# A change to a kernel

A Trainium2 kernel in Tile for eight cores. Each change is traced through the code before it is run; then its result is given, and at the end why.

## The inputs

From the reference program:

~~~python
kernel_name = 'mk_metaformer_d1_conv_nhwc768_r4_41262d'
~~~

The reference program's inputs, by name, type and shape, before any split over the cores:

~~~text
x: bfloat16 [4, 32, 32, 192]
L0_conv_Wq: bfloat16 [192, 192]
L0_conv_bq: bfloat16 [192]
L0_conv_Wk: bfloat16 [192, 192]
L0_conv_bk: bfloat16 [192]
L0_conv_Wv: bfloat16 [192, 192]
L0_conv_bv: bfloat16 [192]
L0_conv_Wp: bfloat16 [192, 192]
L0_conv_bp: bfloat16 [192]
L0_conv_rel_h: bfloat16 [63, 16]
L0_conv_rel_w: bfloat16 [63, 16]
L0_ffn_w1: bfloat16 [768, 192]
L0_ffn_b1: bfloat16 [768]
L0_ffn_alpha_w1: bfloat16 [768]
L0_ffn_alpha_a1: bfloat16 [192]
L0_ffn_w2: bfloat16 [192, 768]
L0_ffn_b2: bfloat16 [192]
L0_ffn_alpha_w2: bfloat16 [192]
L0_ffn_alpha_a2: bfloat16 [768]
~~~

## The kernel

This version passes the check below.

~~~python
import concourse.bass as bass
from concourse import mybir
F32 = mybir.dt.float32
BF = mybir.dt.bfloat16
I8 = mybir.dt.int8
I32 = mybir.dt.int32
ACT = mybir.ActivationFunctionType
OP = mybir.AluOpType
AX = mybir.AxisListType
ET = mybir.EngineType
def input_shard_spec():
    return {"x": (("core_a", "core_b"), None, None, None)}
def win(ap, dims):
    return bass.AP(ap.tensor, ap.offset, [list(ap.ap[0])] + [list(d) for d in dims])
def kernel(tc, ins, outs):
    nc = tc.nc
    pe, dve, act, pool = nc.tensor, nc.vector, nc.scalar, nc.gpsimd
    from contextlib import ExitStack
    with ExitStack() as es:
        sb = es.enter_context(tc.tile_pool(name="sb", bufs=1))
        wk = es.enter_context(tc.tile_pool(name="wk", bufs=2))
        pp = es.enter_context(tc.tile_pool(name="pp", bufs=8))
        psS = es.enter_context(tc.tile_pool(name="psS", bufs=2, space=bass.MemoryType.PSUM))
        psM = es.enter_context(tc.tile_pool(name="psM", bufs=1, space=bass.MemoryType.PSUM))
        Mb = psM.tile([128, 512], F32, name="Mb")
        Obf = psM.tile([128, 512], F32, name="Ob")
        Ob = Obf[:, :].rearrange("p (i n) -> p i n", i=2)
        def S_tile(shape=(128, 3, 512), dt=F32):
            return psS.tile(list(shape), dt, name="S", tag="S")
        def M_view(rows, dt, *dims):
            n = 1
            for d in dims:
                n *= d
            v = Mb[0:rows, :] if dt == F32 else Mb[0:rows, :].bitcast(dt)
            names = "abc"[:len(dims)]
            return v[:, 0:n].rearrange(f"p ({' '.join(names)}) -> p {' '.join(names)}", **dict(zip(names, dims)))
        es.enter_context(tc.manual_schedule(engines={ET.PE, ET.Activation, ET.DVE}))
        xin = ins["x"].rearrange("b h w c -> (b h w) c")
        x = sb.tile([128, 8, 192], BF, name="x")
        xv = xin.rearrange("(p j) c -> p j c", j=8)
        nc.sync.dma_start(out=x[:, 0:4, :], in_=xv[:, 0:4, :])
        nc.scalar.dma_start(out=x[:, 4:8, :], in_=xv[:, 4:8, :])
        act.preload_act_table_set("natural_log_exp_and_others")
        def cload(name, shape, src, eng=nc.sync):
            t = sb.tile(shape, BF, name=name)
            eng.dma_start(out=t[:], in_=src)
            return t
        wq_s = cload("wq_s", [96, 2, 192], ins["L0_conv_Wq"].rearrange("(k p) n -> p k n", p=96))
        rel_s = sb.tile([63, 2, 16], BF, name="rel_s")
        nc.sync.dma_start(out=rel_s[:, 0, :], in_=ins["L0_conv_rel_w"][:, :])
        nc.sync.dma_start(out=rel_s[:, 1, :], in_=ins["L0_conv_rel_h"][:, :])
        wk_s = cload("wk_s", [96, 2, 192], ins["L0_conv_Wk"].rearrange("(k p) n -> p k n", p=96))
        ppid = nc.tensor.partition_id()
        phalf = pe.snap((ppid % 2) * 512)
        poff = pe.snap(16 - (ppid % 2) * 16)
        warm = sb.tile([128, 512], BF, name="warm")
        dve.memset(warm[:].bitcast(I32), 0)
        wqp = sb.tile([128, 2, 12, 32], BF, name="wqp")
        wkp = sb.tile([128, 2, 12, 32], BF, name="wkp")
        wv = sb.tile([128, 2, 192], BF, name="wv")
        dve.memset(wqp[:].bitcast(I32), 0)
        nc.sync.dma_start(out=wqp[96:97, 1, :, 0:16], in_=ins["L0_conv_bq"].rearrange("(o h c) -> o h c", o=1, c=16))
        nc.sync.dma_start(out=wv[0:96], in_=ins["L0_conv_Wv"].rearrange("(k p) n -> p k n", p=96))
        nc.sync.dma_start(out=wv[96:97, 1, :], in_=ins["L0_conv_bv"][None, :])
        io = sb.tile([128, 128], I32, name="io")
        pool.iota(io[:], [[1, 128]], base=128, channel_multiplier=-1)
        ioj = sb.tile([63, 63], I32, name="ioj")
        pool.iota(ioj[:], [[1, 63]], base=0, channel_multiplier=1)
        pool.memset(wkp[:].bitcast(I32), 0)
        rhw = sb.tile([63, 2, 4, 128], BF, name="rhw")
        pool.memset(rhw[:].bitcast(I32), 0)
        xnT = sb.tile([128, 2, 1024], BF, name="xnT")
        ident = sb.tile([128, 128], BF, name="ident")
        dve.tensor_single_scalar(ident[:], io[:], 128.0, OP.is_equal)
        j62 = sb.tile([63, 63], BF, name="j62")
        dve.tensor_single_scalar(j62[:], ioj[:], 62.0, OP.is_equal)
        io2 = sb.tile([128, 128], I32, name="io2")
        dve.tensor_single_scalar(io2[:], io[:], 31, OP.bitwise_and)
        i32t = sb.tile([128, 128], BF, name="i32t")
        dve.tensor_single_scalar(i32t[:], io2[:], 0.0, OP.is_equal)
        ohT = sb.tile([128, 32, 32], BF, name="ohT")
        dve.tensor_copy(ohT[:], i32t[:, 0:32].unsqueeze(2).to_broadcast([128, 32, 32]))
        eps6 = sb.tile([128, 1], F32, name="eps6")
        dve.memset(eps6[:], 1e-6)
        eps5 = sb.tile([128, 1], F32, name="eps5")
        dve.memset(eps5[:], 1e-5)
        pool.memset(xnT[96:97, 1, :].bitcast(I32), 0x3F803F80)
        spid = nc.sync.partition_id()
        shalf = spid % 2
        xo = sb.tile([128, 2, 2, 192], BF, name="xo")
        nc.sync.dma_start(out=xo[:], in_=xin[bass.ds(shalf * 512, 512), :].rearrange("(c p j) n -> p c j n", c=2, j=2))
        w1 = cload("w1", [128, 6, 192], ins["L0_ffn_w1"].rearrange("(p k) c -> p k c", k=6))
        w2 = cload("w2", [96, 2, 768], ins["L0_ffn_w2"].rearrange("(p k) n -> p k n", k=2))
        aw1 = cload("aw1", [128, 6], ins["L0_ffn_alpha_w1"].rearrange("(p k) -> p k", k=6))
        b1 = cload("b1", [128, 6], ins["L0_ffn_b1"].rearrange("(p k) -> p k", k=6))
        aw2 = cload("aw2", [96, 2], ins["L0_ffn_alpha_w2"].rearrange("(p k) -> p k", k=2))
        def bload(name, n):
            return cload(name, [128, n], ins[name][None, :].to_broadcast([128, n]))
        wp = sb.tile([128, 3, 192], BF, name="wp")
        pool.memset(wp[:].bitcast(I32), 0)
        for h in range(4):
            nc.sync.dma_start(out=wp[32 * h:32 * h + 16, :, :],
                              in_=ins["L0_conv_Wp"].rearrange("(g h c) n -> h c g n", h=4, c=16)[h])
        bp = bload("L0_conv_bp", 192)
        b2 = bload("L0_ffn_b2", 192)
        aw2b = bload("L0_ffn_alpha_w2", 192)
        aa1 = bload("L0_ffn_alpha_a1", 192)
        aa2 = bload("L0_ffn_alpha_a2", 768)
        def warmup(n, w=512):
            for i in range(n):
                pe.matmul(Obf[:, 0:w], lhsT=warm[:, 0:128], rhs=warm[:, 0:w], start=True, stop=True)
        warmup(10)
        for h in range(4):
            pool.tensor_copy(rhw[:, :, h, 32 * h:32 * h + 16], rel_s[:])
        pool.tensor_copy(wqp[0:96, :, :, 0:16], wq_s[:].rearrange("p k (h c) -> p k h c", c=16))
        pool.tensor_copy(wkp[0:96, :, :, 0:16], wk_s[:].rearrange("p k (h c) -> p k h c", c=16))
        trw = sb.tile([128, 4, 64], BF, name="trw")
        trh = sb.tile([128, 4, 48], BF, name="trh")
        wbw = sb.tile([128, 32, 128], BF, name="wbw")
        wbh = sb.tile([128, 16, 128], BF, name="wbh")
        def rel_tables():
            tw = Mb[:, 0:256].rearrange("p (h a) -> p h a", a=64)
            th = Mb[:, 256:448].rearrange("p (h a) -> p h a", a=48)
            for h in range(4):
                pe.matmul(tw[:, h, 0:63], lhsT=rhw[:, 0, h, :], rhs=j62[:], start=True, stop=True)
            for h in range(4):
                pe.matmul(th[:, h, 0:47], lhsT=rhw[:, 1, h, :], rhs=j62[:, bass.ds(poff, 47)], start=True, stop=True)
            act.copy(trh[:, :, 0:47], th[:, :, 0:47])
            act.copy(trw[:, :, 0:63], tw[:, :, 0:63])
            for h in range(4):
                pool.tensor_copy(wbh[:, :, 32 * h:32 * h + 32], win(trh[:, h, 0:1], [[1, 16], [1, 32]]))
        def rel_windows(h):
            dve.tensor_copy(wbw[:, :, 32 * h:32 * h + 32], win(trw[:, h, 0:1], [[1, 32], [1, 32]]))
        def ln_tiles(n, name):
            return (sb.tile([128, n, 6], F32, name="st" + name), sb.tile([128, n, 2], F32, name="mv" + name),
                    sb.tile([128, 3, n], F32, name="rn" + name))
        def ln_stats(L, src, js):
            for j in js:
                dve.bn_stats(L[0][:, j, :], src(j))
            for j in js:
                dve.bn_aggr(L[1][:, j, :], L[0][:, j:j + 1, :])
        def ln_rstd(L, eps):
            act.activation(L[2][:, 0], L[1][:, :, 1], ACT.Ln, bias=eps[:])
            act.activation(L[2][:, 1], L[2][:, 0], ACT.Exp, scale=-0.5)
        def ln_shift(L, extra=None):
            rs, nb = L[2][:, 1], L[2][:, 2]
            if extra is not None:
                dve.tensor_scalar(rs, rs, extra, None, OP.mult)
            dve.scalar_tensor_tensor(nb, L[1][:, :, 0], -1.0, rs, OP.mult, OP.mult)
            return rs, nb
        xn = sb.tile([128, 8, 192], BF, name="xn")
        xnTv = xnT[0:96].rearrange("c k (p j) -> c k j p", j=8)
        LA = [ln_tiles(4, f"a{q}") for q in range(2)]
        def norm_x(q, jj, eng):
            rs, nb = LA[q][2][:, 1], LA[q][2][:, 2]
            j = 4 * q + jj
            if eng is act:
                act.activation(xn[:, j, :], x[:, j, :], ACT.Identity, bias=nb[:, jj:jj + 1], scale=rs[:, jj:jj + 1])
            else:
                dve.tensor_scalar(xn[:, j, :], x[:, j, :], rs[:, jj:jj + 1], nb[:, jj:jj + 1], OP.mult, OP.add)
        def transpose_x(tp, q, jj):
            for k in range(2):
                pe.transpose(tp[:, k, jj, :], xn[:, 4 * q + jj, 96 * k:96 * k + 96], ident[:])
        ln_stats(LA[0], lambda j: x[:, j, :], range(4))
        ln_rstd(LA[0], eps6)
        rel_tables()
        ln_stats(LA[1], lambda j: x[:, 4 + j, :], range(2))
        ln_shift(LA[0])
        tp0 = S_tile([96, 2, 4, 128], BF)
        for jj in range(2):
            norm_x(0, jj, dve)
        norm_x(0, 3, act)
        ln_stats(LA[1], lambda j: x[:, 4 + j, :], range(2, 4))
        ln_rstd(LA[1], eps6)
        norm_x(0, 2, dve)
        ln_shift(LA[1])
        for jj in range(4):
            transpose_x(tp0, 0, jj)
            warmup(1)
        for jj in range(3):
            norm_x(1, jj, dve)
        norm_x(1, 3, act)
        rel_windows(0)
        rel_windows(1)
        tp1 = S_tile([96, 2, 4, 128], BF)
        act.copy(xnTv[:, 0, 0:4, :], tp0[:, 0])
        for jj in range(4):
            transpose_x(tp1, 1, jj)
            warmup(1)
        dve.tensor_copy(xnTv[:, 1, 0:4, :], tp0[:, 1])
        rel_windows(2)
        rel_windows(3)
        act.copy(xnTv[:, 0, 4:8, :], tp1[:, 0])
        dve.tensor_copy(xnTv[:, 1, 4:8, :], tp1[:, 1])
        KA = (96, 97)
        qg = sb.tile([128, 3, 512], BF, name="qg")
        kg = sb.tile([128, 3, 1024], BF, name="kg")
        vp = sb.tile([128, 8, 12, 32], BF, name="vp")
        qh = sb.tile([128, 3, 512], BF, name="qh")
        qw = sb.tile([128, 3, 512], BF, name="qw")
        pool.memset(vp[:, :, :, 16:32], 1.0)
        qga = qg[:].rearrange("p g (a w) -> p g a w", w=32)
        qwa = qw[:].rearrange("p g (a w) -> p g w a", w=32)
        def mm_q(ps, g):
            for k in range(2):
                pe.matmul(ps, lhsT=wqp[0:KA[k], k, 4 * g:4 * g + 4, :],
                          rhs=xnT[0:KA[k], k, bass.ds(phalf, 512)], start=k == 0, stop=k == 1)
        def mm_k(ps, g, i):
            for k in range(2):
                pe.matmul(ps, lhsT=wkp[0:96, k, 4 * g:4 * g + 4, :], rhs=xnT[0:96, k, 512 * i:512 * i + 512],
                          start=k == 0, stop=k == 1)
        def mm_h(ps, g):
            v = ps.rearrange("p (a w) -> p a w", w=32)
            for a in range(16):
                pe.matmul(v[:, a, :], lhsT=wbh[:, 15 - a, :], rhs=qga[:, g, a, :], start=True, stop=True)
        def mm_w(ps, g):
            v = ps.rearrange("p (w a) -> p w a", a=16)
            for w in range(32):
                pe.matmul(v[:, w, :], lhsT=wbw[:, 31 - w, :], rhs=qga[:, g, :, w], start=True, stop=True)
        def mm_v(ps, b):
            for i in range(2):
                for k in range(2):
                    pe.matmul(ps[:, 192 * i:192 * i + 192], lhsT=xnT[0:KA[k], k, 128 * (b + i):128 * (b + i) + 128],
                              rhs=wv[0:KA[k], k, :], start=k == 0, stop=k == 1)
        def out_w(g, ps):
            dve.tensor_copy(qwa[:, g], ps.rearrange("p (w a) -> p w a", a=16))
        def out_v(b, ps):
            dve.tensor_copy(vp[:, b:b + 2, :, 0:16], ps[:, 0:384].rearrange("p (b h c) -> p b h c", b=2, c=16))
        s0 = S_tile()
        s1 = S_tile()
        mm_q(s0[:, 0, :], 0)
        mm_k(s1[:, 0, :], 0, 0)
        mm_k(s1[:, 1, :], 0, 1)
        dve.tensor_copy(qg[:, 0], s0[:, 0])
        act.mul(kg[:, 0, 0:512], s1[:, 0], 0.25)
        mm_h(s0[:, 1, :], 0)
        mm_w(s0[:, 2, :], 0)
        act.copy(qh[:, 0], s0[:, 1])
        out_w(0, s0[:, 2])
        mm_v(s1[:, 2, :], 0)
        mm_v(Mb, 2)
        mm_v(Obf, 4)
        act.mul(kg[:, 0, 512:1024], s1[:, 1], 0.25)
        out_v(0, s1[:, 2])
        out_v(2, Mb)
        out_v(4, Obf)
        def job_q(g):
            mm_q(Mb[:, :], g)
            dve.tensor_copy(qg[:, g], Mb[:, :])
        def job_k(g, i):
            mm_k(Mb[:, :], g, i)
            dve.tensor_scalar(kg[:, g, 512 * i:512 * i + 512], Mb[:, :], 0.25, None, OP.mult)
        def job_h(g):
            mm_h(Mb, g)
            dve.tensor_copy(qh[:, g], Mb[:, :])
        def job_w(g):
            mm_w(Mb, g)
            out_w(g, Mb)
        def job_v(b):
            mm_v(Mb, b)
            out_v(b, Mb)
        W = {}
        def prep_scalars():
            a1 = sb.tile([128, 4], F32, name="a1")
            dve.tensor_reduce(a1[:, 0:1], aa1[:], AX.X, OP.add)
            dve.tensor_reduce(a1[:, 1:2], aa2[:], AX.X, OP.add)
            dve.tensor_scalar(a1[:, 0:1], a1[:, 0:1], 1.0 / 192, None, OP.mult)
            dve.tensor_scalar(a1[:, 1:2], a1[:, 1:2], 1.0 / 768, None, OP.mult)
            dve.reciprocal(a1[:, 2:4], a1[:, 0:2])
            a1m, a2m, W["ia1"], W["ia2"] = (a1[:, i:i + 1] for i in range(4))
            W["s1"] = sb.tile([128, 6], F32, name="s1")
            dve.tensor_scalar(W["s1"][:], aw1[:], a1m, None, OP.mult)
            W["b1"] = sb.tile([128, 6], F32, name="b1f")
            dve.tensor_copy(W["b1"][:], b1[:])
            W["gam"] = sb.tile([128, 192], F32, name="gam")
            dve.tensor_scalar(W["gam"][:], aw2b[:], a2m, None, OP.mult)
            lim = sb.tile([128, 4], F32, name="lim")
            dve.tensor_scalar(lim[:, 0:1], W["ia2"], 10.0, None, OP.mult)
            dve.tensor_scalar(lim[:, 1:2], W["ia2"], -10.0, None, OP.mult)
            dve.tensor_tensor(lim[:, 2:3], lim[:, 0:1], lim[:, 1:2], OP.max)
            dve.tensor_tensor(lim[:, 3:4], lim[:, 0:1], lim[:, 1:2], OP.min)
            dve.tensor_scalar(lim[:, 0:1], lim[:, 2:3], 7.0, None, OP.min)
            W["hi"] = lim[:, 0:1]
            lo8 = sb.tile([128, 1], I8, name="lo8")
            dve.tensor_scalar(lo8[:], lim[:, 3:4], -8.0, None, OP.max)
            dve.tensor_copy(lim[:, 1:2], lo8[:])
            W["lo"] = lim[:, 1:2]
            W["iaw1"] = sb.tile([128, 6], F32, name="iaw1")
            dve.reciprocal(W["iaw1"][:], aw1[:])
            W["iaw2"] = sb.tile([96, 2], F32, name="iaw2")
            dve.reciprocal(W["iaw2"][:], aw2[:])
            W["xr"] = sb.tile([128, 2, 2, 192], F32, name="xr")
            pool.tensor_tensor(W["xr"][:], xo[:], bp[:].unsqueeze(1).unsqueeze(1).to_broadcast([128, 2, 2, 192]), OP.add)
        w18 = sb.tile([128, 6, 192], I8, name="w18")
        wq1 = sb.tile([128, 6, 192], BF, name="wq1")
        w28 = sb.tile([96, 2, 768], I8, name="w28")
        wq2 = sb.tile([96, 2, 768], BF, name="wq2")
        wq1T = sb.tile([96, 2, 6, 128], BF, name="wq1T")
        wq2T = sb.tile([128, 6, 192], BF, name="wq2T")
        wq2v = wq2[:].rearrange("p c (h k) -> p c k h", k=6)
        wq2Tv = wq2T[:].rearrange("p k (d c) -> p c k d", c=2)
        def prep_w1(i):
            for k in (3 * i, 3 * i + 1, 3 * i + 2):
                dve.tensor_scalar(w18[:, k], w1[:, k], W["iaw1"][:, k:k + 1], None, OP.mult)
            dve.tensor_scalar(wq1[:, 3 * i:3 * i + 3], w18[:, 3 * i:3 * i + 3], 7.0, -8.0, OP.min, OP.max)
        def prep_w2(c):
            dve.tensor_scalar(w28[:, c], w2[:, c], W["iaw2"][:, c:c + 1], None, OP.mult)
            dve.tensor_scalar(wq2[:, c], w28[:, c], 7.0, -8.0, OP.min, OP.max)
        def job_w1t(c):
            m = M_view(96, BF, 6, 128)
            for k in range(6):
                pe.transpose(m[:, k, :], wq1[:, k, 96 * c:96 * c + 96], ident[:])
            dve.tensor_copy(wq1T[:, c], m)
        def job_w2t(c):
            m = M_view(128, BF, 6, 96)
            for k in range(6):
                pe.transpose(m[:, k, :], wq2v[:, c, k, :], ident[0:96, 0:96])
            dve.tensor_copy(wq2Tv[:, c], m)
        on = sb.tile([128, 3, 512], BF, name="on")
        onv = on[:].rearrange("p g (c t j) -> p g c j t", c=2, j=2)
        t_ = sb.tile([128, 2, 2, 192], F32, name="t_")
        tb = sb.tile([128, 2, 2, 192], F32, name="tb")
        xq8 = sb.tile([128, 2, 2, 192], I8, name="xq8")
        xq = sb.tile([128, 2, 2, 192], BF, name="xq")
        xqT = sb.tile([96, 2, 2, 256], BF, name="xqT")
        hq = sb.tile([128, 2, 6, 256], BF, name="hq")
        yo = sb.tile([128, 2, 2, 192], BF, name="yo")
        yf = sb.tile([128, 2, 2, 192], F32, name="yf")
        LB = [ln_tiles(2, f"b{c}") for c in range(2)]
        def tail_proj(c):
            m = M_view(128, F32, 2, 192)
            for j in range(2):
                for g in range(3):
                    pe.matmul(m[:, j], lhsT=onv[:, g, c, j, :], rhs=wp[:, g, :], start=g == 0, stop=g == 2)
            for j in range(2):
                dve.tensor_tensor(t_[:, c, j], m[:, j], W["xr"][:, c, j], OP.add)
            pool.tensor_tensor(tb[:, c], t_[:, c], b2[:].unsqueeze(1).to_broadcast([128, 2, 192]), OP.add)
            ln_stats(LB[c], lambda j: t_[:, c, j, :], range(2))
        def tail_rstd(c):
            ln_rstd(LB[c], eps5)
        def tail_quant(c):
            rs, nb = ln_shift(LB[c], W["ia1"])
            for j in range(2):
                dve.tensor_scalar(xq8[:, c, j], t_[:, c, j], rs[:, j:j + 1], nb[:, j:j + 1], OP.mult, OP.add)
                dve.tensor_scalar(xq[:, c, j], xq8[:, c, j], 7.0, -8.0, OP.min, OP.max)
        def tail_xqT(c):
            m = M_view(96, BF, 2, 2, 128)
            for j in range(2):
                for k in range(2):
                    pe.transpose(m[:, k, j, :], xq[:, c, j, 96 * k:96 * k + 96], ident[:])
            dve.tensor_copy(xqT[:, c].rearrange("p k (j t) -> p k j t", j=2), m)
        def tail_ffn1(c):
            s = S_tile([128, 6, 256])
            for k in range(6):
                for i in range(2):
                    pe.matmul(s[:, k, :], lhsT=wq1T[:, i, k, :], rhs=xqT[:, c, i], start=i == 0, stop=i == 1)
            act.preload_act_table_set("gelu_and_others")
            for k in range(6):
                gl = wk.tile([128, 256], F32, name="gl")
                act.activation(gl[:], s[:, k, :], ACT.Gelu, bias=W["b1"][:, k:k + 1], scale=W["s1"][:, k:k + 1])
                g8 = wk.tile([128, 256], I8, name="g8")
                dve.tensor_scalar(g8[:], gl[:], W["ia2"], W["hi"], OP.mult, OP.min)
                dve.tensor_scalar(hq[:, c, k], g8[:], W["lo"], None, OP.max)
            if c == 0:
                act.preload_act_table_set("natural_log_exp_and_others")
        def tail_ffn2(c):
            m = M_view(128, F32, 2, 192)
            for k in range(6):
                for j in range(2):
                    pe.matmul(m[:, j], lhsT=hq[:, c, k, 128 * j:128 * j + 128], rhs=wq2T[:, k, :],
                              start=k == 0 and j == 0, stop=k == 5 and j == 1)
            for j in range(2):
                dve.tensor_tensor(yf[:, c, j], m[:, j], W["gam"][:], OP.mult)
                dve.tensor_tensor(yo[:, c, j], yf[:, c, j], tb[:, c, j], OP.add)
        every = [sb.tile([128, 8, 384], BF, name=f"every{c}") for c in range(2)]
        ov = outs[0].rearrange("b h w c -> (b h w c)").rearrange("(r c p f) -> c p r f", r=8, c=2, p=128)
        def tail_gather(c):
            with tc.collective(replica_groups=[list(range(8))], shared_outs=[every[c][:]], sems=1) as cc:
                (recv,) = cc.sems
                cc.remote_dma_broadcast_einops(every[c][:], yo[:, c].rearrange("p j c -> p (j c)"), remote_sem=recv,
                                               repeat="R p f -> S p R f")
                cc.wait_inc(recv, 16, acquire=[every[c][:]])
            if c == 0:
                nc.sync.dma_start(out=ov[c], in_=every[c][:])
            else:
                nc.sync.dma_start(out=ov[c, :, 0:4], in_=every[c][:, 0:4])
                nc.scalar.dma_start(out=ov[c, :, 4:8], in_=every[c][:, 4:8])
        seq = [(c, g, b2_, h) for c in range(2) for g in range(3) for b2_ in range(4) for h in range(4)]
        tiles = [seq[3 * i:3 * i + 3] for i in range(32)]
        quads = [(c, g, b2_) for c in range(2) for g in range(3) for b2_ in range(4)]
        O, P = {}, {}
        def scores(t):
            s = S_tile()
            def each():
                for sub in range(2):
                    for i, (c, g, bb, h) in enumerate(tiles[t]):
                        yield (s[:, i, 256 * sub:256 * sub + 256], slice(32 * h, 32 * h + 32), g, 2 * bb + sub,
                               slice(256 * c, 256 * c + 256), sub)
            for o, r, g, b, q, sub in each():
                pe.matmul(o, lhsT=kg[r, g, 128 * b:128 * b + 128], rhs=qg[r, g, q], start=sub == 0, stop=False)
            for o, r, g, b, q, sub in each():
                pe.matmul(o, lhsT=ohT[r, 4 * b:4 * b + 4, :], rhs=qh[r, g, q],
                          start=False, stop=False)
            for o, r, g, b, q, sub in each():
                pe.matmul(o, lhsT=i32t[r, :], rhs=qw[r, g, q], start=False, stop=sub == 1)
            p = pp.tile([128, 3, 512], BF, name="P", tag="P")
            act.activation(p[:], s[:], ACT.Exp)
            for i, job in enumerate(tiles[t]):
                P[job] = p[:, i, :]
        def av(quad):
            c, g, bb = quad
            if bb == 0:
                O[c, g] = Ob[:, (3 * c + g) % 2, :]
            for sub in range(2):
                for h in range(4):
                    pe.matmul(O[c, g][32 * h:32 * h + 32], lhsT=vp[:, 2 * bb + sub, 4 * g + h, :],
                              rhs=P[c, g, bb, h][:, 256 * sub:256 * sub + 256],
                              start=bb == 0 and sub == 0, stop=bb == 3 and sub == 1)
            if bb == 3:
                normalise(c, g)
        def normalise(c, g):
            l = wk.tile([128, 256], F32, name="l")
            dve.stream_shuffle(l[:], O[c, g], [16] * 32)
            r = wk.tile([128, 256], F32, name="r")
            if (c, g) != (1, 2):
                dve.reciprocal(r[:], l[:])
            else:
                act.activation(r[:], l[:], ACT.Ln)
                act.activation(r[:], r[:], ACT.Exp, scale=-1.0)
            dve.tensor_tensor(on[:, g, 256 * c:256 * c + 256], O[c, g], r[:], OP.mult)
        plan = {
            0: [(job_v, 6)], 1: [(job_q, 1)], 2: [(job_k, 1, 0)], 3: [(job_w, 1)], 4: [(job_h, 1)], 5: [(job_k, 1, 1)],
            6: [(job_q, 2)], 7: [(job_k, 2, 0)], 8: [(job_w, 2)], 9: [(job_h, 2)], 10: [(job_k, 2, 1), (prep_scalars,)],
            11: [(prep_w1, 0)], 12: [(prep_w1, 1)], 13: [(job_w1t, 0), (prep_w2, 0)], 14: [(job_w1t, 1), (prep_w2, 1)],
            15: [(job_w2t, 0)], 16: [(job_w2t, 1)],
            21: [(tail_proj, 0)], 23: [(tail_rstd, 0), (tail_quant, 0)], 25: [(tail_xqT, 0)], 26: [(tail_ffn1, 0)],
            30: [(tail_ffn2, 0), (tail_gather, 0)],
        }
        nq = 0
        for t in range(32):
            scores(t)
            if t % 2 == 1:
                while nq < 24 and 4 * nq + 3 < 3 * (t - 1):
                    av(quads[nq])
                    nq += 1
            for f, *a in plan.get(t, ()):
                f(*a)
        while nq < 24:
            av(quads[nq])
            nq += 1
        tail_proj(1)
        tail_rstd(1)
        tail_quant(1)
        tail_xqT(1)
        tail_ffn1(1)
        tail_ffn2(1)
        tail_gather(1)
~~~

## The check

Each version is built for the chip and then run in the instruction-level simulator with its race detector on. The run must end, and the outputs must be finite and agree with the reference within bounds. A version can fail by a data race, a semaphore race, a deadlock, NaN or inf, wrong values, a read of memory that it has not written, or a refusal by the build. The simulator fills memory that was never written with NaN and refuses most reads of bytes that still belong to an earlier tile. Tile gives a tile its slot at its first write; tiles of one tag take their slots in the order in which the code first writes them, while other ready work may be reordered; a deadlock over slots is found when the kernel is built. The race detector takes semaphore waits and drains, with what follows from them, as order. Queue order serves between TensorE's matmuls and transposes, except in the row-tile case below; on another engine it does not order a compute instruction's write after an earlier compute instruction's read, whatever the distance. It also counts as data races, when nothing orders them, two engines on one PSUM bank and 32-partition quadrant, reads included; two matmuls from different row tiles of one tiling mode into one bank and quadrant; and two Pool instructions in which different Q7 cores both read or both write the same 16 partitions, the cores being counted from each operand's start partition. A wait on an engine's compute instruction covers its earlier compute instructions. Most reads of SBUF or PSUM bytes last written under another tensor's name are refused, padding included.

## Change 1, to the kernel above

~~~diff
--- before.py
+++ after.py
@@ -20,13 +20,9 @@
         sb = es.enter_context(tc.tile_pool(name="sb", bufs=1))
         wk = es.enter_context(tc.tile_pool(name="wk", bufs=2))
         pp = es.enter_context(tc.tile_pool(name="pp", bufs=8))
-        psS = es.enter_context(tc.tile_pool(name="psS", bufs=2, space=bass.MemoryType.PSUM))
         psM = es.enter_context(tc.tile_pool(name="psM", bufs=1, space=bass.MemoryType.PSUM))
         Mb = psM.tile([128, 512], F32, name="Mb")
-        Obf = psM.tile([128, 512], F32, name="Ob")
-        Ob = Obf[:, :].rearrange("p (i n) -> p i n", i=2)
-        def S_tile(shape=(128, 3, 512), dt=F32):
-            return psS.tile(list(shape), dt, name="S", tag="S")
+        Ob = psM.tile([128, 512], F32, name="Ob")
         def M_view(rows, dt, *dims):
             n = 1
             for d in dims:
@@ -59,9 +55,10 @@
         wkp = sb.tile([128, 2, 12, 32], BF, name="wkp")
         wv = sb.tile([128, 2, 192], BF, name="wv")
         dve.memset(wqp[:].bitcast(I32), 0)
-        nc.sync.dma_start(out=wqp[96:97, 1, :, 0:16], in_=ins["L0_conv_bq"].rearrange("(o h c) -> o h c", o=1, c=16))
+        nc.sync.dma_start(out=wqp[112:113, 1, :, 0:16], in_=ins["L0_conv_bq"].rearrange("(o h c) -> o h c", o=1, c=16))
+        dve.memset(wv[96:128, 1, :].bitcast(I32), 0)
         nc.sync.dma_start(out=wv[0:96], in_=ins["L0_conv_Wv"].rearrange("(k p) n -> p k n", p=96))
-        nc.sync.dma_start(out=wv[96:97, 1, :], in_=ins["L0_conv_bv"][None, :])
+        nc.sync.dma_start(out=wv[112:113, 1, :], in_=ins["L0_conv_bv"][None, :])
         io = sb.tile([128, 128], I32, name="io")
         pool.iota(io[:], [[1, 128]], base=128, channel_multiplier=-1)
         ioj = sb.tile([63, 63], I32, name="ioj")
@@ -78,13 +75,17 @@
         dve.tensor_single_scalar(io2[:], io[:], 31, OP.bitwise_and)
         i32t = sb.tile([128, 128], BF, name="i32t")
         dve.tensor_single_scalar(i32t[:], io2[:], 0.0, OP.is_equal)
-        ohT = sb.tile([128, 32, 32], BF, name="ohT")
-        dve.tensor_copy(ohT[:], i32t[:, 0:32].unsqueeze(2).to_broadcast([128, 32, 32]))
+        wbh = sb.tile([128, 32, 4, 32], BF, name="wbh")
+        idv = ident[:].rearrange("p (h c) -> p h c", c=32)[:, :, 0:16].unsqueeze(1).to_broadcast([128, 16, 4, 16])
+        dve.tensor_copy(wbh[:, 0:16, :, 0:16], idv)
+        e112 = sb.tile([128, 1], F32, name="e112")
+        dve.tensor_copy(e112[:], ident[:, 112:113])
+        xc = xnT[96:128, 1, :].rearrange("p (r a w) -> p r a w", r=2, a=16)
+        idk = ident[96:128, 96:112]
         eps6 = sb.tile([128, 1], F32, name="eps6")
         dve.memset(eps6[:], 1e-6)
         eps5 = sb.tile([128, 1], F32, name="eps5")
         dve.memset(eps5[:], 1e-5)
-        pool.memset(xnT[96:97, 1, :].bitcast(I32), 0x3F803F80)
         spid = nc.sync.partition_id()
         shalf = spid % 2
         xo = sb.tile([128, 2, 2, 192], BF, name="xo")
@@ -106,21 +107,27 @@
         aw2b = bload("L0_ffn_alpha_w2", 192)
         aa1 = bload("L0_ffn_alpha_a1", 192)
         aa2 = bload("L0_ffn_alpha_a2", 768)
+        psP = tc.tile_pool(name="psP", bufs=1, space=bass.MemoryType.PSUM)
+        pP = psP.__enter__()
+        def P_tile(i, shape=(128, 512), dt=F32):
+            return pP.tile(list(shape), dt, name=f"P{i}", tag=f"P{i}")
         def warmup(n, w=512):
             for i in range(n):
-                pe.matmul(Obf[:, 0:w], lhsT=warm[:, 0:128], rhs=warm[:, 0:w], start=True, stop=True)
+                pe.matmul(Ob[:, 0:w], lhsT=warm[:, 0:128], rhs=warm[:, 0:w], start=True, stop=True)
         warmup(10)
         for h in range(4):
             pool.tensor_copy(rhw[:, :, h, 32 * h:32 * h + 16], rel_s[:])
         pool.tensor_copy(wqp[0:96, :, :, 0:16], wq_s[:].rearrange("p k (h c) -> p k h c", c=16))
         pool.tensor_copy(wkp[0:96, :, :, 0:16], wk_s[:].rearrange("p k (h c) -> p k h c", c=16))
+        pool.tensor_scalar(wkp[96:128, 1, :, 16:32], idk.unsqueeze(1).to_broadcast([32, 12, 16]), 4.0, None, OP.mult)
+        pool.tensor_copy(wbh[:, 16:32, :, 0:16], idv)
         trw = sb.tile([128, 4, 64], BF, name="trw")
         trh = sb.tile([128, 4, 48], BF, name="trh")
         wbw = sb.tile([128, 32, 128], BF, name="wbw")
-        wbh = sb.tile([128, 16, 128], BF, name="wbh")
         def rel_tables():
-            tw = Mb[:, 0:256].rearrange("p (h a) -> p h a", a=64)
-            th = Mb[:, 256:448].rearrange("p (h a) -> p h a", a=48)
+            tt = P_tile(4)
+            tw = tt[:, 0:256].rearrange("p (h a) -> p h a", a=64)
+            th = tt[:, 256:448].rearrange("p (h a) -> p h a", a=48)
             for h in range(4):
                 pe.matmul(tw[:, h, 0:63], lhsT=rhw[:, 0, h, :], rhs=j62[:], start=True, stop=True)
             for h in range(4):
@@ -128,7 +135,7 @@
             act.copy(trh[:, :, 0:47], th[:, :, 0:47])
             act.copy(trw[:, :, 0:63], tw[:, :, 0:63])
             for h in range(4):
-                pool.tensor_copy(wbh[:, :, 32 * h:32 * h + 32], win(trh[:, h, 0:1], [[1, 16], [1, 32]]))
+                pool.tensor_copy(wbh[:, :, h, 16:32], win(trh[:, h, 0:1], [[1, 32], [1, 16]]))
         def rel_windows(h):
             dve.tensor_copy(wbw[:, :, 32 * h:32 * h + 32], win(trw[:, h, 0:1], [[1, 32], [1, 32]]))
         def ln_tiles(n, name):
@@ -160,43 +167,43 @@
                 dve.tensor_scalar(xn[:, j, :], x[:, j, :], rs[:, jj:jj + 1], nb[:, jj:jj + 1], OP.mult, OP.add)
         def transpose_x(tp, q, jj):
             for k in range(2):
-                pe.transpose(tp[:, k, jj, :], xn[:, 4 * q + jj, 96 * k:96 * k + 96], ident[:])
+                pe.transpose(tp[k][:, jj, :], xn[:, 4 * q + jj, 96 * k:96 * k + 96], ident[:])
         ln_stats(LA[0], lambda j: x[:, j, :], range(4))
+        dve.tensor_scalar(xc, idk.unsqueeze(1).unsqueeze(3).to_broadcast([32, 2, 16, 32]), e112[96:128, :], None, OP.add)
         ln_rstd(LA[0], eps6)
         rel_tables()
         ln_stats(LA[1], lambda j: x[:, 4 + j, :], range(2))
         ln_shift(LA[0])
-        tp0 = S_tile([96, 2, 4, 128], BF)
+        tp0 = [P_tile(i, (96, 4, 128), BF) for i in (0, 1)]
+        tp1 = [P_tile(i, (96, 4, 128), BF) for i in (2, 3)]
+        norm_x(0, 3, act)
         for jj in range(2):
             norm_x(0, jj, dve)
-        norm_x(0, 3, act)
         ln_stats(LA[1], lambda j: x[:, 4 + j, :], range(2, 4))
         ln_rstd(LA[1], eps6)
         norm_x(0, 2, dve)
         ln_shift(LA[1])
+        norm_x(1, 3, act)
         for jj in range(4):
             transpose_x(tp0, 0, jj)
             warmup(1)
         for jj in range(3):
             norm_x(1, jj, dve)
-        norm_x(1, 3, act)
+        act.copy(xnTv[:, 0, 0:4, :], tp0[0][:])
         rel_windows(0)
-        rel_windows(1)
-        tp1 = S_tile([96, 2, 4, 128], BF)
-        act.copy(xnTv[:, 0, 0:4, :], tp0[:, 0])
         for jj in range(4):
             transpose_x(tp1, 1, jj)
             warmup(1)
-        dve.tensor_copy(xnTv[:, 1, 0:4, :], tp0[:, 1])
+        dve.tensor_copy(xnTv[:, 1, 0:4, :], tp0[1][:])
+        act.copy(xnTv[:, 0, 4:8, :], tp1[0][:])
+        dve.tensor_copy(xnTv[:, 1, 4:8, :], tp1[1][:])
+        rel_windows(1)
         rel_windows(2)
-        rel_windows(3)
-        act.copy(xnTv[:, 0, 4:8, :], tp1[:, 0])
-        dve.tensor_copy(xnTv[:, 1, 4:8, :], tp1[:, 1])
-        KA = (96, 97)
+        KA = (96, 113)
         qg = sb.tile([128, 3, 512], BF, name="qg")
         kg = sb.tile([128, 3, 1024], BF, name="kg")
         vp = sb.tile([128, 8, 12, 32], BF, name="vp")
-        qh = sb.tile([128, 3, 512], BF, name="qh")
+        qh = [sb.tile([128, 3, 512], BF, name=f"qh{i}") for i in range(2)]
         qw = sb.tile([128, 3, 512], BF, name="qw")
         pool.memset(vp[:, :, :, 16:32], 1.0)
         qga = qg[:].rearrange("p g (a w) -> p g a w", w=32)
@@ -207,14 +214,14 @@
                           rhs=xnT[0:KA[k], k, bass.ds(phalf, 512)], start=k == 0, stop=k == 1)
         def mm_k(ps, g, i):
             for k in range(2):
-                pe.matmul(ps, lhsT=wkp[0:96, k, 4 * g:4 * g + 4, :], rhs=xnT[0:96, k, 512 * i:512 * i + 512],
+                pe.matmul(ps, lhsT=wkp[0:KA[k], k, 4 * g:4 * g + 4, :], rhs=xnT[0:KA[k], k, 512 * i:512 * i + 512],
                           start=k == 0, stop=k == 1)
-        def mm_h(ps, g):
-            v = ps.rearrange("p (a w) -> p a w", w=32)
+        def mm_h(ps, g, i):
+            v = ps[:, :].rearrange("p (a w) -> p a w", w=32)
             for a in range(16):
-                pe.matmul(v[:, a, :], lhsT=wbh[:, 15 - a, :], rhs=qga[:, g, a, :], start=True, stop=True)
+                pe.matmul(v[:, a, :], lhsT=wbh[:, 16 * i + 15 - a, :, :], rhs=qga[:, g, a, :], start=True, stop=True)
         def mm_w(ps, g):
-            v = ps.rearrange("p (w a) -> p w a", a=16)
+            v = ps[:, :].rearrange("p (w a) -> p w a", a=16)
             for w in range(32):
                 pe.matmul(v[:, w, :], lhsT=wbw[:, 31 - w, :], rhs=qga[:, g, :, w], start=True, stop=True)
         def mm_v(ps, b):
@@ -223,36 +230,40 @@
                     pe.matmul(ps[:, 192 * i:192 * i + 192], lhsT=xnT[0:KA[k], k, 128 * (b + i):128 * (b + i) + 128],
                               rhs=wv[0:KA[k], k, :], start=k == 0, stop=k == 1)
         def out_w(g, ps):
-            dve.tensor_copy(qwa[:, g], ps.rearrange("p (w a) -> p w a", a=16))
+            dve.tensor_copy(qwa[:, g], ps[:, :].rearrange("p (w a) -> p w a", a=16))
         def out_v(b, ps):
             dve.tensor_copy(vp[:, b:b + 2, :, 0:16], ps[:, 0:384].rearrange("p (b h c) -> p b h c", b=2, c=16))
-        s0 = S_tile()
-        s1 = S_tile()
-        mm_q(s0[:, 0, :], 0)
-        mm_k(s1[:, 0, :], 0, 0)
-        mm_k(s1[:, 1, :], 0, 1)
-        dve.tensor_copy(qg[:, 0], s0[:, 0])
-        act.mul(kg[:, 0, 0:512], s1[:, 0], 0.25)
-        mm_h(s0[:, 1, :], 0)
-        mm_w(s0[:, 2, :], 0)
-        act.copy(qh[:, 0], s0[:, 1])
-        out_w(0, s0[:, 2])
-        mm_v(s1[:, 2, :], 0)
-        mm_v(Mb, 2)
-        mm_v(Obf, 4)
-        act.mul(kg[:, 0, 512:1024], s1[:, 1], 0.25)
-        out_v(0, s1[:, 2])
-        out_v(2, Mb)
-        out_v(4, Obf)
+        q0, k0, k1, h0, h1, w0 = (P_tile(i) for i in range(6))
+        mm_q(q0[:], 0)
+        mm_k(k0[:], 0, 0)
+        dve.tensor_copy(qg[:, 0], q0[:])
+        act.mul(kg[:, 0, 0:512], k0[:], 0.25)
+        mm_v(Mb, 0)
+        mm_v(Ob, 2)
+        mm_h(h0[:], 0, 0)
+        mm_w(w0[:], 0)
+        rel_windows(3)
+        act.copy(qh[0][:, 0], h0[:])
+        out_w(0, w0[:])
+        mm_k(k1[:], 0, 1)
+        mm_h(h1[:], 0, 1)
+        act.mul(kg[:, 0, 512:1024], k1[:], 0.25)
+        out_v(0, Mb)
+        out_v(2, Ob)
+        dve.tensor_copy(qh[1][:, 0], h1[:])
+        psP.__exit__(None, None, None)
+        psS = es.enter_context(tc.tile_pool(name="psS", bufs=2, space=bass.MemoryType.PSUM, reuse_waits="tile"))
+        def S_tile(shape=(128, 3, 512), dt=F32):
+            return psS.tile(list(shape), dt, name="S", tag="S")
         def job_q(g):
             mm_q(Mb[:, :], g)
             dve.tensor_copy(qg[:, g], Mb[:, :])
         def job_k(g, i):
             mm_k(Mb[:, :], g, i)
             dve.tensor_scalar(kg[:, g, 512 * i:512 * i + 512], Mb[:, :], 0.25, None, OP.mult)
-        def job_h(g):
-            mm_h(Mb, g)
-            dve.tensor_copy(qh[:, g], Mb[:, :])
+        def job_h(g, i):
+            mm_h(Mb, g, i)
+            dve.tensor_copy(qh[i][:, g], Mb[:, :])
         def job_w(g):
             mm_w(Mb, g)
             out_w(g, Mb)
@@ -388,7 +399,7 @@
         seq = [(c, g, b2_, h) for c in range(2) for g in range(3) for b2_ in range(4) for h in range(4)]
         tiles = [seq[3 * i:3 * i + 3] for i in range(32)]
         quads = [(c, g, b2_) for c in range(2) for g in range(3) for b2_ in range(4)]
-        O, P = {}, {}
+        P = {}
         def scores(t):
             s = S_tile()
             def each():
@@ -397,10 +408,7 @@
                         yield (s[:, i, 256 * sub:256 * sub + 256], slice(32 * h, 32 * h + 32), g, 2 * bb + sub,
                                slice(256 * c, 256 * c + 256), sub)
             for o, r, g, b, q, sub in each():
-                pe.matmul(o, lhsT=kg[r, g, 128 * b:128 * b + 128], rhs=qg[r, g, q], start=sub == 0, stop=False)
-            for o, r, g, b, q, sub in each():
-                pe.matmul(o, lhsT=ohT[r, 4 * b:4 * b + 4, :], rhs=qh[r, g, q],
-                          start=False, stop=False)
+                pe.matmul(o, lhsT=kg[r, g, 128 * b:128 * b + 128], rhs=qh[b // 4][r, g, q], start=sub == 0, stop=False)
             for o, r, g, b, q, sub in each():
                 pe.matmul(o, lhsT=i32t[r, :], rhs=qw[r, g, q], start=False, stop=sub == 1)
             p = pp.tile([128, 3, 512], BF, name="P", tag="P")
@@ -409,30 +417,35 @@
                 P[job] = p[:, i, :]
         def av(quad):
             c, g, bb = quad
-            if bb == 0:
-                O[c, g] = Ob[:, (3 * c + g) % 2, :]
             for sub in range(2):
                 for h in range(4):
-                    pe.matmul(O[c, g][32 * h:32 * h + 32], lhsT=vp[:, 2 * bb + sub, 4 * g + h, :],
+                    pe.matmul(Ob[32 * h:32 * h + 32, 0:256], lhsT=vp[:, 2 * bb + sub, 4 * g + h, :],
                               rhs=P[c, g, bb, h][:, 256 * sub:256 * sub + 256],
                               start=bb == 0 and sub == 0, stop=bb == 3 and sub == 1)
             if bb == 3:
                 normalise(c, g)
         def normalise(c, g):
             l = wk.tile([128, 256], F32, name="l")
-            dve.stream_shuffle(l[:], O[c, g], [16] * 32)
             r = wk.tile([128, 256], F32, name="r")
+            o = on[:, g, 256 * c:256 * c + 256]
             if (c, g) != (1, 2):
+                ob = wk.tile([128, 256], F32, name="ob")
+                dve.tensor_copy(ob[:], Ob[:, 0:256])
+                dve.stream_shuffle(l[:], ob[:], [16] * 32)
                 dve.reciprocal(r[:], l[:])
+                dve.tensor_tensor(o, ob[:], r[:], OP.mult)
             else:
+                dve.stream_shuffle(l[:], Ob[:, 0:256], [16] * 32)
                 act.activation(r[:], l[:], ACT.Ln)
                 act.activation(r[:], r[:], ACT.Exp, scale=-1.0)
-            dve.tensor_tensor(on[:, g, 256 * c:256 * c + 256], O[c, g], r[:], OP.mult)
+                dve.tensor_tensor(o, Ob[:, 0:256], r[:], OP.mult)
         plan = {
-            0: [(job_v, 6)], 1: [(job_q, 1)], 2: [(job_k, 1, 0)], 3: [(job_w, 1)], 4: [(job_h, 1)], 5: [(job_k, 1, 1)],
-            6: [(job_q, 2)], 7: [(job_k, 2, 0)], 8: [(job_w, 2)], 9: [(job_h, 2)], 10: [(job_k, 2, 1), (prep_scalars,)],
-            11: [(prep_w1, 0)], 12: [(prep_w1, 1)], 13: [(job_w1t, 0), (prep_w2, 0)], 14: [(job_w1t, 1), (prep_w2, 1)],
-            15: [(job_w2t, 0)], 16: [(job_w2t, 1)],
+            0: [(job_q, 1)], 1: [(job_v, 4)], 2: [(job_k, 1, 0)], 3: [(job_w, 1)], 4: [(job_h, 1, 0), (job_v, 6)],
+            5: [(job_k, 1, 1)], 6: [(job_h, 1, 1)],
+            7: [(job_q, 2)], 8: [(job_k, 2, 0)], 9: [(job_w, 2)], 10: [(job_h, 2, 0), (prep_scalars,)],
+            11: [(job_k, 2, 1), (prep_w1, 0)], 12: [(job_h, 2, 1), (prep_w1, 1)],
+            14: [(job_w1t, 0), (prep_w2, 0)], 16: [(job_w1t, 1), (prep_w2, 1)],
+            18: [(job_w2t, 0)], 20: [(job_w2t, 1)],
             21: [(tail_proj, 0)], 23: [(tail_rstd, 0), (tail_quant, 0)], 25: [(tail_xqT, 0)], 26: [(tail_ffn1, 0)],
             30: [(tail_ffn2, 0), (tail_gather, 0)],
         }
@@ -443,6 +456,8 @@
                 while nq < 24 and 4 * nq + 3 < 3 * (t - 1):
                     av(quads[nq])
                     nq += 1
+                    if nq % 4 == 0:
+                        break
             for f, *a in plan.get(t, ()):
                 f(*a)
         while nq < 24:
~~~

### Trace

1. The hunks, in order.
   - Pools: `psS` moves later. `Obf` and the two-half `Ob` become one `Ob` bank.
   - Bias rows of `wqp` and `wv` move from 96 to 112, and `wv[96:128, 1]` gains a DVE memset.
   - `ohT` goes. `wbh` becomes [128, 32, 4, 32]; `e112`, `xc`, `idk` and `idv` appear, and the ones-row memset of `xnT` goes.
   - `psP` holds tags P0 to P5, bufs=1. Pool gains a `tensor_scalar` into `wkp[96:128]` and a copy into `wbh`.
   - `rel_tables` uses P4; `tp0`/`tp1` use P0 to P3; the LN order shifts.
   - `KA` is (96, 113), `qh` is a list of two, and `mm_k` and `mm_h` change.
   - The first group is rewritten on P0 to P5; then `psP` closes and `psS` opens.
   - `scores` loses one matmul pass. `av` and `normalise` use `Ob[:, 0:256]`.
   - `plan` is rescheduled, and a `break` is added in the `av` loop.

2. Bias and one-hot rows. `ident` is 1 where the column equals the partition, so `idk = ident[96:128, 96:112]` is 1 at partition 96+i, column i, for i below 16, and zero on partitions 112 to 127. `e112` is 1 only at partition 112. `xc` at partition 96+i is therefore 1 where key row a equals i in each half r; partition 112 is all ones and 113 to 127 are zero. In `wqp`, rows 96 to 111 of k=1 are zeros from the memset and row 112 is the bias. `wv` has the same zeros from its new memset. Are all 113 contracted rows written? For k=1, yes. For k=0 only 96 are read.

3. K rows. `wkp[96:128, 1, :, 16:32]` is 4 times `idk`. After the 0.25 scale, `kg` rows 32h+16+i hold the one-hot of the key row within its half. Row 112 of `wkp` is zero, so the ones row adds nothing to K.

4. Q rows. `wbh[:, :, h, 0:16]` is the identity slice: DVE writes indices 0 to 15 and Pool 16 to 31. `wbh[:, n, h, 16:32]` is `trh[:, h, n:n+16]`, with n at most 31, so the last index is 46, inside the 47 written columns. With n = 16i+15-a and column c, the table index is 15-a+(16i+c), which is what the old 32-wide window gave for key row 16i+c. `qh[b // 4]` selects the half: blocks 0 to 3 cover key rows 0 to 15. The merged contraction equals the two removed passes.

5. Operands. `xc` is one partition dim plus 2x16x32; its scalar and its input both start at 96, the same quadrant. The memset of `wv` covers 192 bf16, 96 whole words. The operands look legal.

6. Pool cores. `pool.tensor_scalar(wkp[96:128...` starts at 96, while the earlier `wkp` memset starts at 0. If cores count from each operand's start, cores 0 and 1 write what 6 and 7 wrote. The Trainium skill states in its GPSIMD page that consecutive Pool instructions are not a barrier between cores, so a wait is needed. The overlap is a plain WAW that Tile tracks, but whether it emits a wait within Pool is not printed. `idk` and the following `idv` copy also read the same bytes of `ident`, with no dependency between them. This stays possible, not certain.

7. PSUM. `Mb`, `Ob` and P0 to P5 make eight banks. After `psP` exits, `psS` needs 2 x 3 = 6, again eight. P4 goes from `tt` to `h1`, after both ACT copies. P0 to P3 go from the transposes to `q0`, `k0`, `k1` and `h0`, after the four `xnTv` copies. Could the queues form a cycle? DVE places `qg` before `rel_windows(3)`, and `out_w` after it. PE's `mm_w` waits for `rel_windows(3)`, which waits for nothing later. ACT's `norm_x(1, 3, act)` waits for `ln_shift(LA[1])`, which waits for an earlier ACT `Exp`. No cycle appears.

8. Score banks. Job i of a tile always uses bank i and one h, so each bank sees one row tile per use. Only `sub == 0` of the first pass has `start`. `sub` 1 overwrites clear bits in disjoint columns. This is sound under the PSUM rules.

9. AV on one half of `Ob`. The `break` stops after each four quads, so PE does not at once wait for the `normalise` copy. `Ob` is read by DVE before the next start matmul, a WAR between engines that Tile orders.

10. The plan against the scores. The loop is `scores(t)`, then `av`, then `for f, *a in plan.get(t, ())`; jobs in plan[t] are thus traced after `scores(t)`. `seq` gives 16 jobs to each (c, g): g=0 is 0 to 15, g=1 is 16 to 31, g=2 is 32 to 47.
   - t=5 holds jobs 15, 16 and 17, so g=1, bb=0 is first read here. `job_k(1, 0)` is at 2, `job_w(1)` at 3, `job_h(1, 0)` at 4. All precede it.
   - t=8 holds 24 to 26, g=1, bb=2. `job_k(1, 1)` at 5 and `job_h(1, 1)` at 6 precede it.
   - t=10 holds `seq[30:33]`: 30, 31 and 32. Job 32 is (0, 2, 0, 0), g=2. `job_q(2)` is at 7, `job_k(2, 0)` at 8, `job_w(2)` at 9. But the entry is `10: [(job_h, 2, 0), (prep_scalars,)]`.

11. Is `qh[0][:, 2]` written anywhere before? The only writers of `qh[0]` are `act.copy(qh[0][:, 0], h0[:])` and `dve.tensor_copy(qh[i][:, g], Mb[:, :])` in `job_h`. By t=10 only g=0 and g=1 have been written. `scores(10)` issues, for i=2, `rhs=qh[b // 4][r, g, q]` with b=0 and 1, r=0:32, g=2, q=0:256. These bytes have no writer ahead of the read in trace order, and PE's order is fixed by `manual_schedule`. Tile sees the later `job_h` write as a WAR, so it holds that write until after the read. The old plan had `9: [(job_h, 2)]`, one trip earlier.

12. Remaining plan entries. t=13 holds 39, 40 and 41, where bb=2 of g=2 begins. `job_k(2, 1)` at 11 and `job_h(2, 1)` at 12 precede it. c=1 starts at t=16 with everything ready. `job_w1t(0)` at 14 follows both `prep_w1` calls; `job_w2t` at 18 and 20 follows `prep_w2` at 14 and 16, and `tail_ffn2(0)` comes at 30.

13. Weighing. The read of `qh[0][0:32, 2, 0:256]` in `scores(10)` happens on every schedule, before any write of those bytes. `sb` has bufs=1 and its tiles persist, so the bytes are never-written memory, holding NaN. If the read itself were not flagged, NaN would follow through the Exp. The Pool core matter in step 6 is only possible. The forecast is a read of memory never written.

Verdict before the run: it reads memory that it has not written, or goes out of bounds (chance of passing: 3 in 100).

### Result

The version read memory that it had not written, or went out of bounds.

~~~text
concourse.bass_interp.WorkerFailure: Worker process crashed during simulation: 1 (exit code 1), 2 (exit code 1), 3 (exit code 1), 4 (exit code 1), 5 (exit code 1), 6 (exit code 1), 7 (exit code 1), 8 (exit code 1)
Worker 1 raised RuntimeError: Attempt to read data for sbuf tensor wbw_210 (id: 40) accessed memory that's partially uninitialized
(The other workers' errors are in this exception's `raised`, and on stderr.)
~~~

## Trying a fix

The message names `wbw`, partially uninitialized. `mm_w(w0[:], 0)` reads `wbw[:, 31 - w, :]`, all 128 columns, but the rewritten first group calls `rel_windows(3)`, the only writer of columns 96 to 127, one line later. Only `rel_windows(0)` to `rel_windows(2)` precede it. The read therefore has no earlier write to wait for, and the copy becomes a write after a read. The old code had all four windows ahead. A repair must place the fourth call before `mm_w`; directly before it keeps DVE's order behind the `qg` copy. The same slip stands in the plan, as steps 10 and 11 found: `scores(10)` reads `qh[0]` for g=2 before `job_h(2, 0)` in entry 10. Entry 9, after `job_w(2)`, is early enough.

~~~diff
--- before.py
+++ after.py
@@ -242,6 +242,6 @@
         mm_v(Ob, 2)
         mm_h(h0[:], 0, 0)
+        rel_windows(3)
         mm_w(w0[:], 0)
-        rel_windows(3)
         act.copy(qh[0][:, 0], h0[:])
         out_w(0, w0[:])
@@ -443,5 +443,5 @@
             0: [(job_q, 1)], 1: [(job_v, 4)], 2: [(job_k, 1, 0)], 3: [(job_w, 1)], 4: [(job_h, 1, 0), (job_v, 6)],
             5: [(job_k, 1, 1)], 6: [(job_h, 1, 1)],
-            7: [(job_q, 2)], 8: [(job_k, 2, 0)], 9: [(job_w, 2)], 10: [(job_h, 2, 0), (prep_scalars,)],
+            7: [(job_q, 2)], 8: [(job_k, 2, 0)], 9: [(job_w, 2), (job_h, 2, 0)], 10: [(prep_scalars,)],
             11: [(job_k, 2, 1), (prep_w1, 0)], 12: [(job_h, 2, 1), (prep_w1, 1)],
             14: [(job_w1t, 0), (prep_w2, 0)], 16: [(job_w1t, 1), (prep_w2, 1)],
~~~

All of `wbw` is then written ahead of its first read, and `qh[0]` of g=2 ahead of `scores(10)`. Each engine's order stays free of a cycle: the moved DVE copy needs only `trw`, and the second job of entry 9 waits for `out_w` to leave `Mb`. No memory is added. The main risk is a hidden Pool race around `wkp[96:128]` and the two reads of `ident` by different cores, or a fault at the change of PSUM pools. Chance of passing: 77 in 100.

The patched version passed the check.

The run confirms that both moves together pass; neither hunk ran alone, and the patched version was not run on a chip. Each move cures its fault: the reader now has a writer to wait for. In entry 9 PE's `mm_h` must wait for `out_w` to leave `Mb`, and `scores(10)` stands behind it. The forecast's Pool race was not reported. For this check no further place needed mending.

## Why change 1 failed

Tile takes dependencies from the order of the code: a copy traced after its reader is a write after a read, and PE does not wait for it. The rule rests on the code order and the run that failed. In the kernel before the change, `rel_windows(2)` and `rel_windows(3)` stood above every `mm_w`, and `9: [(job_h, 2)]` stood ahead of `scores(10)`; the same rule decides both places.

A chip would be harmed (not run): leftover SBUF bytes would enter output rows 96 to 127 of `w0`, then `qw[:, 0]`.

The trace in hindsight. The forecast was right in kind, but it was reached by a wrong cause: step 11 rests on `qh[0][:, 2]`, which is read later than the tensor of the message.

Step 7 is false where it says "PE's `mm_w` waits for `rel_windows(3)`". The call is traced after `mm_w`, so no such wait exists.

Steps 10 and 11 recount correctly. That second fault is real in the failing version, but its run stopped before reporting it. The patched version lacks it: `9: [(job_w, 2), (job_h, 2, 0)]`.

Step 6's doubt about Pool cores: the patched version keeps those lines, so the check does not object there; about the chip it settles nothing.

To carry over. When a change reorders table-building calls or plan entries around their consumers, check that every slice the consumer reads has its writer earlier in the code: Tile does not make a reader wait for a write traced after it.
